# Layer-norm and RMS reciprocal square roots moved from a ScalarE/VectorE chain to GpSimd

A Trainium2 kernel in raw Bass, reviewed for correctness before it was run.

## The reference

~~~python
import numpy as np
import jax
import jax.numpy as jnp
def _softmax(x, axis=-1):
    return jax.nn.softmax(x, axis=axis)
def _gelu(x):
    return jax.nn.gelu(x, approximate=True)
def _silu(x):
    return jax.nn.silu(x)
def _sigmoid(x):
    return jax.nn.sigmoid(x)
def _layernorm(x, axis=-1, eps=1e-05):
    m = jnp.mean(x, axis=axis, keepdims=True)
    v = jnp.var(x, axis=axis, keepdims=True)
    return (x - m) / jnp.sqrt(v + eps)
def _scatter_add(tgt, idx, src, axis=0):
    return tgt.at[idx].add(src)
def _segment_sum(src, seg, n):
    return jax.ops.segment_sum(src, seg, n)
kernel_name = 'mk_prb_d1_jaxref_r8_b42707'
def setup_inputs(seed: int=0):
    np.random.seed(seed)
    _w = jnp.asarray
    def _L0_attn_setup():
        import jax, jax.numpy as jnp
        import numpy as np
        B, T, D, R = (4, 256, 128, 32)
        key = jax.random.key(seed)
        kx, ku = jax.random.split(key)
        x = jax.random.normal(kx, (B, T, D), dtype=jnp.float32)
        U = jax.random.normal(ku, (D, R), dtype=jnp.float32) * 0.05
        return {'x': x, 'U': U}
    _L0_attn_in = _L0_attn_setup()
    def _L0_ffn_setup():
        import jax, jax.numpy as jnp
        import numpy as np
        B, S, H = (4, 256, 128)
        E, K = (8, 2)
        I_R, I_S = (4 * H, 8 * H)
        CAP_FACTOR = 1.25
        SCALE = 1.0
        key = jax.random.key(seed)
        ks = jax.random.split(key, 9)
        std = 0.02
        return {'x': jax.random.normal(ks[0], (B, S, H), jnp.float32), 'router_w': std * jax.random.normal(ks[1], (E, H), jnp.float32), 'rg': std * jax.random.normal(ks[2], (E, H, I_R), jnp.float32), 'ru': std * jax.random.normal(ks[3], (E, H, I_R), jnp.float32), 'rd': std * jax.random.normal(ks[4], (E, I_R, H), jnp.float32), 'sg': std * jax.random.normal(ks[5], (H, I_S), jnp.float32), 'su': std * jax.random.normal(ks[6], (H, I_S), jnp.float32), 'sd': std * jax.random.normal(ks[7], (I_S, H), jnp.float32)}
    _L0_ffn_in = _L0_ffn_setup()
    _d = {'L0_attn_x': _L0_attn_in['x'], 'L0_attn_U': _L0_attn_in['U'], 'L0_ffn_router_w': _L0_ffn_in['router_w'], 'L0_ffn_rg': _L0_ffn_in['rg'], 'L0_ffn_ru': _L0_ffn_in['ru'], 'L0_ffn_rd': _L0_ffn_in['rd'], 'L0_ffn_sg': _L0_ffn_in['sg'], 'L0_ffn_su': _L0_ffn_in['su'], 'L0_ffn_sd': _L0_ffn_in['sd']}
    _x0 = _d['L0_attn_x']
    _d['L0_attn_x'] = jax.random.normal(jax.random.fold_in(jax.random.key(seed), 1), (4, 512, 128), dtype=_x0.dtype)
    del _x0
    return _d
def reference(L0_attn_x, L0_attn_U, L0_ffn_router_w, L0_ffn_rg, L0_ffn_ru, L0_ffn_rd, L0_ffn_sg, L0_ffn_su, L0_ffn_sd):
    def _L0_attn_ref(x, U):
        import jax, jax.numpy as jnp
        import numpy as np
        B, T, D, R = (4, 256, 128, 32)
        y = jnp.einsum('btd,dr->btr', x, U)
        n = jnp.sum(y * y, axis=-1)
        cross = jnp.einsum('btr,bjr->btj', y, y)
        dist_sq = n[:, :, None] + n[:, None, :] - 2.0 * cross
        attn = jax.nn.softmax(-dist_sq, axis=-1)
        return jnp.einsum('btj,bjd->btd', attn, x)
    def _L0_ffn_ref(x, router_w, rg, ru, rd, sg, su, sd):
        import jax, jax.numpy as jnp
        import numpy as np
        B, S, H = (4, 256, 128)
        E, K = (8, 2)
        I_R, I_S = (4 * H, 8 * H)
        CAP_FACTOR = 1.25
        SCALE = 1.0
        b, s, h = x.shape
        T = b * s
        capacity = max(int(CAP_FACTOR * T / E), 1)
        xf = x.reshape(T, h)
        eps = jnp.finfo(x.dtype).eps
        xn = xf * jax.lax.rsqrt(jnp.mean(xf * xf, axis=-1, keepdims=True) + eps)
        logits = xn @ router_w.T
        probs = jax.nn.softmax(logits, axis=-1)
        topk_p, topk_i = jax.lax.top_k(probs, K)
        rw = topk_p / jnp.sum(topk_p, axis=-1, keepdims=True)
        one_hot = jax.nn.one_hot(topk_i, E, dtype=x.dtype)
        mask = one_hot.sum(1)
        wdense = (one_hot * rw[..., None]).sum(1)
        sel = mask.T.astype(bool)
        order = jnp.argsort(~sel, axis=1, stable=True)
        dispatch = order[:, :capacity]
        count = sel.sum(axis=1)
        valid = (jnp.arange(capacity)[None, :] < count[:, None]).astype(x.dtype)
        xg = xf[dispatch]
        gate = jax.nn.silu(jnp.einsum('ech,ehi->eci', xg, rg))
        up = jnp.einsum('ech,ehi->eci', xg, ru)
        eout = jnp.einsum('eci,eih->ech', gate * up, rd)
        w = jnp.take_along_axis(wdense.T, dispatch, axis=1)
        contrib = eout * (w * valid)[..., None]
        routed = jnp.zeros_like(xf).at[dispatch.reshape(-1)].add(contrib.reshape(-1, h))
        shared = jax.nn.silu(x @ sg) * (x @ su) @ sd
        return shared + SCALE * routed.reshape(b, s, h)
    x = L0_attn_x
    xn = _layernorm(x, axis=-1)
    x = x + _L0_attn_ref(xn, L0_attn_U) + _L0_ffn_ref(xn, L0_ffn_router_w, L0_ffn_rg, L0_ffn_ru, L0_ffn_rd, L0_ffn_sg, L0_ffn_su, L0_ffn_sd)
    return x
_drawn_inputs = setup_inputs
def setup_inputs(seed=0):
    import zlib
    import numpy as np
    out = dict(_drawn_inputs(seed))
    spreads = {}
    factors = {'L0_attn_U': 8.0,
     'L0_ffn_router_w': 8.0,
     'L0_ffn_rg': 8.0,
     'L0_ffn_ru': 8.0,
     'L0_ffn_rd': 8.0,
     'L0_ffn_sg': 6.802,
     'L0_ffn_su': 6.762,
     'L0_ffn_sd': 6.765}
    for name, (base, spread) in spreads.items():
        noise = np.random.default_rng([zlib.crc32(name.encode()), seed]).standard_normal(out[name].shape)
        drawn = base * np.exp(spread * noise) if base else spread * noise
        out[name] = jnp.asarray(drawn.astype(out[name].dtype))
    for name, factor in factors.items():
        out[name] = (out[name] * factor).astype(out[name].dtype)
    return out
~~~

## The kernel before

This version passed the check below.

Parts that the change does not touch are left out, as marked.

~~~python
from contextlib import ExitStack
import concourse.bass as bass
from concourse import mybir
ALU = mybir.AluOpType
ACT = mybir.ActivationFunctionType
AX_X = mybir.AxisListType.X
F32 = mybir.dt.float32
F32R = mybir.dt.float32r
BF16 = mybir.dt.bfloat16
I32 = mybir.dt.int32
P = 128
LN_EPS = 1e-5
RMS_EPS = 1.1920928955078125e-07
CAP_FACTOR = 1.25
TOP_K = 2
def moe_attention_kernel(nc, x_in, U_in, rw_in, rg_in, ru_in, rd_in, sg_in, su_in, sd_in, out):
    B, S, D = x_in.shape
    R = U_in.shape[1]
    E, _, IR = rg_in.shape
    IS = sg_in.shape[1]
    assert D == P and S == 512 and R == 32 and TOP_K == 2
    T = B * S
    NT = T // P
    TG = S // P
    CAP = max(int(CAP_FACTOR * T / E), 1)
    CR = IR // P
    CS = IS // P
    NO_SLOT = E * CAP
    TAIL = CAP - 2 * P
    assert 0 < TAIL <= P and E <= 8
    PASSES = [(0,), (1, 2, 3)]
    pass_of = [i for i, gs in enumerate(PASSES) for _ in gs]
    assert len(pass_of) == B
    WARMING = 60
    EARLY = B - 1
    RW = D + 2
    XB = 5
    ON_DVE = [2, 3, 2, 2]
    ON_POOL = [1, 0, 1, 1]
    by_pool = [sum(ON_POOL[:g + 1]) for g in range(B)]
    WIDE = range(1, EARLY)
    NR = slice(3 * R, 3 * R + 4 * B)
    SPREAD = ()
    ORDER = [("block", b, c) for b in range(EARLY) for c in range(CS)]
    for e in range(E):
        ORDER += [("expert", e, c) for c in range(CR)]
        if e in SPREAD:
            ORDER.append(("block", B - 1, SPREAD.index(e)))
    ORDER += [("block", B - 1, c) for c in range(len(SPREAD), CS)]
    at = {chunk: q for q, chunk in enumerate(ORDER)}
    FIRST = at["block", WIDE[0], 0]
    SPLIT = [q for q, (kind, i, _) in enumerate(ORDER) if kind == "expert" or i in WIDE]
    nth_split = {q: w for w, q in enumerate(SPLIT)}
    PARTS = 4
    LAG = 3
    JOBS = [("block", b) for b in WIDE] + [("expert", e) for e in range(E)]
    END = at["expert", E - 1, CR - 1]
    CLOSE = END + 2
# ... lines 59 to 72 left out
    DVE_WEIGHTS = 5
    DVE_DOWN_WEIGHTS = 4
    EW = 5
    RD = 4
    slots_dram = nc.dram_tensor("slots_dram", (E * CAP, RW), F32).ap()
    routed_dram = nc.dram_tensor("routed_dram", (2 * T, D), F32).ap()
# ... lines 79 to 81 left out
    with ExitStack() as ctx:
        def sb(name, shape, dt=F32):
            return ctx.enter_context(nc.sbuf_tensor(name, shape, dt))
        def sem(name):
            return ctx.enter_context(nc.semaphore(name))
# ... lines 87 to 107 left out
        seg = sb("seg", [P, E * NT])
        place_i = sb("place_i", [P, 2, NT], I32)
        later = sb("later", [P, NT])
        later_i = sb("later_i", [P, NT], I32)
        slot0_i = sb("slot0_i", [P, E, NT], I32)
        assert CAP % (2 * R) == 0 and (E - 1) * CAP < 256 * 2 * R
        slot0 = sb("slot0", [P, E, NT], BF16)
        half = sb("half", [P, 4 * B])
        rw_raw = sb("rw_raw", [E, D])
        U_raw = sb("U_raw", [P, R])
        UW_hi = sb("UW_hi", [P, 3 * R + E], F32R)
        UW_lo = sb("UW_lo", [P, 3 * R + E], F32R)
        U_hi, U_lo = [t[:, 0:3 * R].rearrange("p (j r) -> p j r", j=3) for t in (UW_hi, UW_lo)]
        rw_hi, rw_lo = [t[:, 3 * R:3 * R + E] for t in (UW_hi, UW_lo)]
        yL = sb("yL", [P, T], F32R)
        yR = sb("yR", [P, T], F32R)
        rden = sb("rden", [P, NT])
        stats = sb("stats", [P, NT, 6])
        mv = sb("mv", [P, NT, 2])
        ve = sb("ve", [P, 2, NT])
        root = sb("root", [P, 2, NT])
        nw_a = sb("nw_a", [P, 2, NT])
        nw_b = sb("nw_b", [P, 2, NT])
        nw_c = sb("nw_c", [P, 2, NT])
        rstd = sb("rstd", [P, 2, NT])
        nmr = sb("nmr", [P, NT])
        std = sb("std", [P, NT])
        rms = sb("rms", [P, NT])
        z = sb("z", [P, NT, E])
        z2 = sb("z2", [P, NT, E])
        key = sb("key", [P, NT, E])
        chosen = sb("chosen", [P, 2, NT, E])
        sel = sb("sel", [P, NT, E], BF16)
        m1 = sb("m1", [P, NT])
        m2 = sb("m2", [P, NT])
        experts = sb("experts", [P, 2, NT])
        i1, i2 = experts[:, 0, :], experts[:, 1, :]
        ends = sb("ends", [P, 2, NT])
        gap = sb("gap", [P, NT])
        e2 = sb("e2", [P, NT])
        th = sb("th", [P, NT])
        incl = sb("incl", [P, E, NT])
        pos = sb("pos", [P, E, NT])
        over = sb("over", [P, 2, NT])
# ... lines 152 to 187 left out
        with ExitStack() as room:
            probs = room.enter_context(nc.sbuf_tensor("probs", [P, 2, TG, S], F32))
            ysq = room.enter_context(nc.sbuf_tensor("ysq", [P, S], F32))
            norm_parts = room.enter_context(nc.sbuf_tensor("norm_parts", [P, S], F32R))
            lgT = room.enter_context(nc.sbuf_tensor("lgT", [P, S], F32))
        with ExitStack() as room:
            ew_more = room.enter_context(nc.sbuf_tensor("ew_more", [P, 2, 2, 2, IR], F32R))
            rd_more = room.enter_context(nc.sbuf_tensor("rd_more", [P, 2, 2, CR, D], F32R))
        with ExitStack() as room:
            routed = room.enter_context(nc.sbuf_tensor("routed", [P, 2, NT, D], F32))
        bank = [ctx.enter_context(nc.psum_tensor(f"bank{i}", [P, 512], F32)) for i in range(8)]
# ... lines 199 to 208 left out
        LR = slice(3 * R, 3 * R + E)
        FIRST_BANKS = [(0, 1), (2, 3), (4, 5), (6, 7), (1, 2), (1, 2), (3, 0), (1, 2)]
        assert len(FIRST_BANKS) == FIRST
        y_kept = turned_out
        BEGUN = 7
        AHEAD = 4
# ... lines 215 to 222 left out
        lg_ps = bank[0][:, :].rearrange("p (j g i) -> p j g i", j=TG, g=B)[:, :, :, 0:E]
        rank_cols = slice(NT * 2 * E, NT * 3 * E)
        rank_ps = bank[0][:, rank_cols].rearrange("p (e t) -> p e t", e=E)
        tot_ps = bank[0][:, NT * 3 * E:NT * 4 * E]
        x_in_s = [sem(f"x_loaded{g}") for g in range(B)]
        x_second_half = sem("x_second_half")
        rw_loaded, U_loaded = sem("rw_loaded"), sem("U_loaded")
        sw_loaded = [sem(f"sw_loaded{h}") for h in range(CS // 2)]
        sd_loaded = sem("sd_loaded")
        ew_loaded = [sem(f"ew_loaded{i}") for i in range(2)]
        rd_loaded = [sem(f"rd_loaded{i}") for i in range(2)]
        xg_loaded = [sem(f"xg_loaded{i}") for i in range(XB)]
        xg_padded = sem("xg_padded")
        slots_emptied = sem("slots_emptied")
        scattered = sem("scattered")
        eo_written = [sem(f"eo_written{i}") for i in range(2)]
        routed_loaded = [[sem(f"routed_loaded{k}{g}") for g in range(B)] for k in range(2)]
        row2_copied = sem("row2_copied")
        routed_zeroed = sem("routed_zeroed")
        out_written = sem("out_written")
        pool_step = sem("pool_step")
        ids_set, ident_set, consts = sem("ids_set"), sem("ident_set"), sem("consts")
        fill_set, fill_zeroed = sem("fill_set"), sem("fill_zeroed")
        ones_set, slot0_set = sem("ones_set"), sem("slot0_set")
        dve_step = sem("dve_step")
        ve_ready = sem("ve_ready")
        root_ready = sem("root_ready")
        rstd_ready, nmr_ready = sem("rstd_ready"), sem("nmr_ready")
        xn_ready = sem("xn_ready")
        xn_ready_act, xn_ready_pool = sem("xn_ready_act"), sem("xn_ready_pool")
        lgT_zeroed = sem("lgT_zeroed")
        rw_turned, rw_hi_s, rw_ready = sem("rw_turned"), sem("rw_hi_s"), sem("rw_ready")
        U_hi_s, U_ready = sem("U_hi_s"), sem("U_ready")
        xnT_turned, xnT_hi_s, xnT_ready = sem("xnT_turned"), sem("xnT_hi_s"), sem("xnT_ready")
        lgT_copied, lg_done = sem("lgT_copied"), sem("lg_done")
        y_kept_s = sem("y_kept_s")
        second_ready, later_ready, ends_ready = sem("second_ready"), sem("later_ready"), sem("ends_ready")
        y_done, y_hi_s, y_ready = sem("y_done"), sem("y_hi_s"), sem("y_ready")
        ysq_ready, n_done, nhi_ready = sem("ysq_ready"), sem("n_done"), sem("nhi_ready")
        norm_split, yL_ready = sem("norm_split"), sem("yL_ready")
        y_lo_s, first_yR = sem("y_lo_s"), sem("first_yR")
        rms_ready, logits_read = sem("rms_ready"), sem("logits_read")
        m2_ready, e2_asked, e2_ready = sem("m2_ready"), sem("e2_asked"), sem("e2_ready")
        sel_ready, rank_done = sem("sel_ready"), sem("rank_done")
        pos_ready = sem("pos_ready")
        slots_ready = sem("slots_ready")
        score_done, prob_ready = sem("score_done"), sem("prob_ready")
# ... lines 270 to 294 left out
        def _(sp):
# ... lines 296 to 309 left out
            def load_shared(h, first, last):
                cols = slice(2 * P * first, 2 * P * last)
                sp.dma_start(sw_raw[:, 0, cols], sg_in[:, cols]).then_inc(sw_loaded[h], 16)
                sp.dma_start(sw_raw[:, 1, cols], su_in[:, cols]).then_inc(sw_loaded[h], 16)
# ... lines 314 to 388 left out
        def _(pool):
            steps = [0]
            def after(ins):
                steps[0] += 1
                ins.then_inc(pool_step, 1)
                pool.wait_ge(pool_step, steps[0])
            G = nc.gpsimd
            G.iota(fill[:, 1:2].bitcast(I32), pattern=[[0, 1]], base=2 * T, channel_multiplier=0
# ... lines 397 to 399 left out
            G.iota(e_ids_i[:, :], pattern=[[1, E]], base=0, channel_multiplier=0).then_inc(ids_set, 1)
            G.memset(minus_ones[:, :], -1.0)
            after(G.memset(ones_f[:, :], 1.0))
            G.affine_select(out=ident[:, :], in_=ones_f[:, :], compare_op=ALU.is_equal,
                            fill=0.0, base=0, pattern=[[-1, P]], channel_multiplier=1).then_inc(ident_set, 1)
            G.affine_select(out=tri[:, :], in_=minus_ones[:, :], compare_op=ALU.is_ge,
                            fill=0.0, base=0, pattern=[[-1, P]], channel_multiplier=1)
            pool.wait_ge(ident_set, 1)
            rows = ident[:, NR].rearrange("p (i k) -> p i k", k=2)
            G.tensor_tensor(row_pairs[:, :], rows[:, :, 0], rows[:, :, 1], ALU.add)
            los = ident[:, NR].rearrange("p (i k) -> p i k", k=4)
            after(G.tensor_tensor(lo_rows[:, :], los[:, :, 1], los[:, :, 2], ALU.add))
            after(G.tensor_tensor(lo_pairs[:, :], lo_rows[:, 0:2], lo_rows[:, 2:4], ALU.add))
            after(G.tensor_tensor(minus_lo[:, :], lo_pairs[:, 0:1], lo_pairs[:, 1:2], ALU.add))
            G.tensor_scalar(minus_lo[:, :], minus_lo[:, :], -1.0, None, ALU.mult)
            G.affine_select(out=seg[:, :].rearrange("p (e t) -> p e t", e=E),
                            in_=ones_f[:, 0:E * NT].rearrange("p (e t) -> p e t", e=E),
                            compare_op=ALU.is_gt, fill=0.0, base=0,
                            pattern=[[0, E], [1, NT]], channel_multiplier=0).then_inc(consts, 1)
            pool.wait_ge(consts, 1)
            G.memset(xg[TAIL:P, :, 2, :], 0.0).then_inc(xg_padded, 1)
            pool.wait_ge(xg_padded, 1)
            G.memset(lgT[:, :], 0.0).then_inc(lgT_zeroed, 1)
            def split_shared(i):
                cols = slice(2 * P * i, 2 * P * (i + 1))
                pool.wait_ge(sw_hi_s, i + 1)
                G.tensor_tensor(sw_lo[:, :, cols], sw_raw[:, :, cols], sw_hi[:, :, cols].bitcast(F32),
                                ALU.subtract).then_inc(sw_ready, 1)
            def normalize(g):
                t = TG * g + ON_DVE[g]
                pool.wait_ge(rstd_ready, pass_of[g] + 1)
                G.tensor_scalar(xn[:, t, :], acc[:, t, :], mv[:, t, 0:1], rstd[:, 0, t:t + 1],
                                ALU.subtract, ALU.mult).then_inc(xn_ready_pool, 1)
            normalize(0)
            split_shared(0)
            split_shared(1)
            pool.wait_ge(U_hi_s, 1)
            pool.wait_ge(rstd_ready, len(PASSES))
            for j in range(3):
                last = G.tensor_tensor(U_lo[:, j, :], U_raw[:, :], U_hi[:, j, :].bitcast(F32), ALU.subtract)
            last.then_inc(U_ready, 1)
            pool.wait_ge(sw_ready_dve, 1)
            normalize(2)
            normalize(3)
            after(G.tensor_tensor(std[:, :], ve[:, 0, :], rstd[:, 0, :], ALU.mult))
            G.tensor_tensor(rms[:, :], std[:, :], rstd[:, 1, :], ALU.mult).then_inc(rms_ready, 1)
            split_shared(3)
            def route_places():
                pool.wait_ge(later_ready, 1)
                after(G.tensor_scalar(later_i[:, :], later[:, :], float(T), None, ALU.mult))
                G.tensor_tensor(row1[:, :, 1].bitcast(I32), place_i[:, 0, :], later_i[:, :], ALU.add)
                after(G.tensor_tensor(row2[:, :, 1].bitcast(I32), place_i[:, 1, :], later_i[:, :], ALU.subtract))
            def route_gap():
                pool.wait_ge(m2_ready, 1)
                after(G.tensor_tensor(gap[:, :], m2[:, :], m1[:, :], ALU.subtract))
                G.tensor_scalar(gap[:, :], gap[:, :], -87.5, None, ALU.max).then_inc(e2_asked, 1)
            def route_weights():
                pool.wait_ge(e2_ready, 1)
                after(G.tensor_scalar(row1[:, :, 0], th[:, :], -0.5, 0.5, ALU.mult, ALU.add))
                after(G.tensor_tensor(row2[:, :, 0], row1[:, :, 0], e2[:, :], ALU.mult))
            route_gap()
            pool.wait_ge(second_ready, 1)
            G.tensor_scalar(ends[:, :, :], experts[:, :, :], float(CAP), float(CAP), ALU.mult, ALU.add
                            ).then_inc(ends_ready, 1)
            route_places()
            route_weights()
            pool.wait_ge(slots_emptied, 16)
            pool.wait_ge(xn_ready, B)
            pool.wait_ge(xn_ready_act, B)
            pool.wait_ge(xn_ready_pool, by_pool[B - 1])
            pool.wait_ge(row2_copied, 16)
            pool.wait_ge(slots_ready, 1)
            for t in range(NT):
                for k, row in enumerate((row1, row2)):
# ... lines 474 to 476 left out
            def split_weights(e):
                pool.wait_ge(ew_hi_s, 2 * (e + 1))
                hi, lo = weights_of(e)
                G.tensor_tensor(lo, ew_raw[:, e % 2, :, :], hi.bitcast(F32), ALU.subtract).then_inc(ew_split_pool, 1)
            def split_down_weights(e):
                pool.wait_ge(rd_hi_s, e + 1)
                hi, lo = down_weights_of(e)
                G.tensor_tensor(lo, rd_raw[:, e % 2, :, :], hi.bitcast(F32), ALU.subtract).then_inc(rd_split_pool, 1)
            def write_routed(e):
                pool.wait_ge(eo_ready, e + 1)
                for r in range(3):
                    n = P if r < 2 else TAIL
                    G.indirect_dma_start(
                        routed_dram, bass.IndirectOffsetOnAxis(xg[0:n, e % XB, r, 1:2].bitcast(I32), 0),
                        eo[0:n, e % 2, r, :], None,
                        bounds_check=2 * T - 1, oob_is_err=False).then_inc(eo_written[e % 2], 16)
            pool.wait_ge(routed_zeroed, 16)
            for e in range(E):
                if e + EW < E:
                    split_weights(e + EW)
                write_routed(e)
                if e + RD < E:
                    split_down_weights(e + RD)
        @block.scalar
        def _(act):
            C = nc.scalar
            def root_of(gs):
                ts = slice(TG * gs[0], TG * (gs[-1] + 1))
                act.wait_ge(ve_ready, pass_of[gs[0]] + 1)
                C.activation(root[:, :, ts], ve[:, :, ts], ACT.Sqrt, scale=0.25).then_inc(root_ready, 1)
            def normalize(g):
                act.wait_ge(nmr_ready, pass_of[g] + 1)
                for t in range(TG * g + ON_DVE[g] + ON_POOL[g], TG * g + TG):
                    last = C.activation(xn[:, t, :], acc[:, t, :], ACT.Identity, bias=nmr[:, t:t + 1],
                                        scale=rstd[:, 0, t:t + 1])
                last.then_inc(xn_ready_act, 1)
            def turned_hi(g):
                act.wait_ge(xnT_turned, g + 1)
                C.copy(xnT_hi[:, S * g:S * g + S], tokens_b[g][:, :]).then_inc(xnT_hi_s, 1)
            def y_hi(g):
                cols = slice(S * g, S * g + S)
                C.copy(yL[0:3 * R, cols], y_source(g)[0:3 * R, :])
                C.copy(yR[0:3 * R, cols], y_source(g)[0:3 * R, :]).then_inc(y_hi_s, 1)
            def keep_y():
                act.wait_ge(y_done, 3)
                C.copy(y_kept[0:3 * R, :], y_b[2][0:3 * R, :]).then_inc(y_kept_s, 1)
            def square_y(g):
                own, copy = slice(R * g, R * g + R), slice(R * min(g, 2), R * min(g, 2) + R)
                if g == 2:
                    act.wait_ge(y_kept_s, 1)
# ... lines 527 to 535 left out
            def n_left(g):
                act.wait_ge(norm_split, 1)
                C.activation(yL[NR, S * g:S * g + S], norm_parts[NR, :].bitcast(F32), ACT.Identity,
                             bias=first_two[g][NR, :], scale=last_two[g][NR, :]).then_inc(yL_ready, 1)
            def first_n_right():
                C.activation(yR[NR, 0:S], norm_parts[NR, :].bitcast(F32), ACT.Identity,
                             bias=last_two[0][NR, :], scale=first_two[0][NR, :]).then_inc(first_yR, 1)
            def exps(b, js=range(TG)):
                for j in js:
                    t = TG * b + j
                    act.wait_ge(score_done, t + 1)
                    if j == 0 and b >= 2:
                        act.wait_ge(att_done, 2 * (b - 1))
                    C.activation(probs[:, b % 2, j, :], bank[j][:, :], ACT.Exp, scale=2.0
                                 ).then_inc(prob_ready, 1)
            def silu_chunk(q):
# ... lines 552 to 572 left out
                    elif e >= 3:
                        act.wait_ge(att_done, 2 * B)
                C.copy(weights_of(e)[0][:, w, :], ew_raw[:, e % 2, w, :]).then_inc(ew_hi_s, 1)
            def round_down_weights(e):
                act.wait_ge(rd_loaded[e % 2], 16 * (e // 2 + 1))
                if e >= RD:
                    act.wait_ge(parts_used, nth_split[at["expert", e - RD, CR - 1]] + 1)
                elif e >= 2:
                    act.wait_ge(y_ready, B - 1)
                    act.wait_ge(lg_done, 1)
                C.copy(down_weights_of(e)[0], rd_raw[:, e % 2, :, :]).then_inc(rd_hi_s, 1)
            def slots_hi(e):
                act.wait_ge(xg_turned, e + 1)
                if e >= 2:
                    act.wait_ge(chunk_done, at["expert", e - 2, CR - 1] + 1)
                C.copy(xgT_hi[:, e % 2, :], turn_b[0][:, 0:CAP]).then_inc(xg_hi_s, 1)
            def round_shared(i):
                cols = slice(2 * P * i, 2 * P * (i + 1))
                act.wait_ge(sw_loaded[i], 32)
                C.copy(sw_hi[:, :, cols], sw_raw[:, :, cols]).then_inc(sw_hi_s, 1)
            root_of(PASSES[0])
            normalize(0)
            round_shared(0)
            turned_hi(0)
            round_shared(1)
            act.wait_ge(U_loaded, 16)
            for j in range(3):
                last = C.copy(U_hi[:, j, :], U_raw[:, :])
            last.then_inc(U_hi_s, 1)
            act.wait_ge(rw_turned, 1)
            C.copy(rw_hi, rw_ps).then_inc(rw_hi_s, 1)
            round_shared(2)
            root_of(PASSES[1])
            silu_chunk(0)
            normalize(1)
            silu_chunk(1)
            normalize(2)
            turned_hi(1)
            silu_chunk(2)
            normalize(3)
            silu_chunk(3)
            turned_hi(2)
            silu_chunk(4)
            turned_hi(3)
            round_shared(3)
            act.wait_ge(lgT_zeroed, 1)
            copy_logits(0)
            copy_logits(1)
            copy_logits(2)
            keep_y()
            silu_chunk(5)
            square_y(0)
            square_y(1)
# ... lines 626 to 633 left out
            C.activation(e2[:, :], gap[:, :], ACT.Exp)
            C.activation(th[:, :], gap[:, :], ACT.Tanh, scale=0.5).then_inc(e2_ready, 1)
            n_left(0)
            first_n_right()
# ... lines 638 to 649 left out
            C.copy(sd_hi, sd[:, :, :]).then_inc(sd_hi_s, 1)
            for q in range(FIRST, len(ORDER)):
                kind, i, c = ORDER[q]
                if job_after(q) is not None:
                    copy_out(job_after(q))
                silu_chunk(q)
                if q == CLOSE:
                    copy_out(len(JOBS) - 1)
                if q - 1 in nth_split:
                    split_hi(q - 1)
# ... lines 660 to 687 left out
        def _(dve):
            steps = [0]
            V = nc.vector
# ... lines 691 to 693 left out
            def settle():
                dve.wait_ge(dve_step, steps[0])
            def then(ins):
                mark(ins)
                settle()
# ... lines 699 to 710 left out
            V.tensor_copy(slot0[:, :, :], slot0_i[:, :, :]).then_inc(slot0_set, 1)
            def stats_of(g):
                dve.wait_ge(x_in_s[g], 16)
                for t in range(TG * g, TG * g + TG):
                    if t == 2:
                        dve.wait_ge(x_second_half, 16)
                    last = V.bn_stats(stats[:, t, :], acc[:, t, :])
                mark(last)
            def variances_of(gs):
                settle()
                ts = slice(TG * gs[0], TG * (gs[-1] + 1))
                for t in range(ts.start, ts.stop):
                    last = V.bn_aggr(mv[:, t, :], stats[:, t, :])
                then(last)
                V.tensor_scalar(ve[:, 0, ts], mv[:, ts, 1], LN_EPS, None, ALU.add)
                V.tensor_scalar(ve[:, 1, ts], mv[:, ts, 1], 1.0 + RMS_EPS, LN_EPS * RMS_EPS, ALU.mult, ALU.add
                                ).then_inc(ve_ready, 1)
            def split_router():
                dve.wait_ge(rw_hi_s, 1)
                V.tensor_tensor(rw_lo, rw_ps, rw_hi.bitcast(F32), ALU.subtract).then_inc(rw_ready, 1)
            def rstd_of(gs):
                ts = slice(TG * gs[0], TG * (gs[-1] + 1))
                n = pass_of[gs[0]] + 1
                dve.wait_ge(root_ready, n)
                then(V.reciprocal(nw_a[:, :, ts], root[:, :, ts]))
                then(V.tensor_tensor(nw_b[:, :, ts], nw_a[:, :, ts], ve[:, :, ts], ALU.mult))
                then(V.scalar_tensor_tensor(out=nw_c[:, :, ts], in0=nw_b[:, :, ts], scalar=0.25,
                                            in1=root[:, :, ts], op0=ALU.mult, op1=ALU.add))
                V.reciprocal(rstd[:, :, ts], nw_c[:, :, ts]).then_inc(rstd_ready, 1)
                dve.wait_ge(rstd_ready, n)
                V.scalar_tensor_tensor(out=nmr[:, ts], in0=mv[:, ts, 0], scalar=-1.0, in1=rstd[:, 0, ts],
                                       op0=ALU.mult, op1=ALU.mult).then_inc(nmr_ready, 1)
            def normalize(g):
                for t in range(TG * g, TG * g + ON_DVE[g]):
                    last = V.tensor_scalar(xn[:, t, :], acc[:, t, :], mv[:, t, 0:1], rstd[:, 0, t:t + 1],
                                           ALU.subtract, ALU.mult)
                last.then_inc(xn_ready, 1)
            def turned_lo(g):
                cols = slice(S * g, S * g + S)
                dve.wait_ge(xnT_hi_s, g + 1)
                V.tensor_tensor(xnT_lo[:, cols], tokens_b[g][:, :], xnT_hi[:, cols].bitcast(F32),
                                ALU.subtract).then_inc(xnT_ready, 1)
            def per_token(ap):
                return ap.rearrange("p (t o) -> p t o", o=1).to_broadcast([P, NT, E])
            ids = e_ids[:, :].rearrange("p (o e) -> p o e", o=1).to_broadcast([P, NT, E])
            def route_logits():
                dve.wait_ge(lg_done, 1)
                V.tensor_tensor(z[:, :, :].rearrange("p (g j) e -> p j g e", g=B),
                                lg_ps,
                                rms[:, :].rearrange("p (g j o) -> p j g o", g=B, o=1
                                                    ).to_broadcast([P, TG, B, E]), ALU.mult).then_inc(logits_read, 1)
                dve.wait_ge(logits_read, 1)
                mark(V.tensor_reduce(m1[:, :], z[:, :, :], AX_X, ALU.max))
            def route_first():
                settle()
                then(V.tensor_tensor(key[:, :, :], z[:, :, :], per_token(m1[:, :]), ALU.is_lt))
                then(V.scalar_tensor_tensor(out=z2[:, :, :], in0=key[:, :, :], scalar=float(E), in1=ids,
                                            op0=ALU.mult, op1=ALU.add))
                then(V.tensor_reduce(i1, z2[:, :, :], AX_X, ALU.min))
                mark(V.tensor_tensor(chosen[:, 0, :, :], ids, per_token(i1), ALU.is_equal))
            def route_next():
                settle()
                then(V.scalar_tensor_tensor(out=z2[:, :, :], in0=chosen[:, 0, :, :], scalar=-1e38, in1=z[:, :, :],
                                            op0=ALU.mult, op1=ALU.add))
                V.tensor_reduce(m2[:, :], z2[:, :, :], AX_X, ALU.max).then_inc(m2_ready, 1)
                dve.wait_ge(m2_ready, 1)
                mark(V.tensor_tensor(key[:, :, :], z2[:, :, :], per_token(m2[:, :]), ALU.is_lt))
            def route_second():
                settle()
                then(V.scalar_tensor_tensor(out=z2[:, :, :], in0=key[:, :, :], scalar=float(E), in1=ids,
                                            op0=ALU.mult, op1=ALU.add))
                V.tensor_reduce(i2, z2[:, :, :], AX_X, ALU.min).then_inc(second_ready, 1)
            def route_chosen():
                dve.wait_ge(second_ready, 1)
                then(V.tensor_tensor(chosen[:, 1, :, :], ids, per_token(i2), ALU.is_equal))
                V.tensor_tensor(sel[:, :, :], chosen[:, 0, :, :], chosen[:, 1, :, :], ALU.add
                                ).then_inc(sel_ready, 1)
            def route_order():
# ... lines 789 to 793 left out
            def route_slots():
                flat = lambda a: a.rearrange("p e t -> p (e t)")
                dve.wait_ge(rank_done, 1)
                then(V.tensor_tensor_scan(flat(incl[:, :, :]), seg[:, :], tot_ps, 0.0, ALU.mult, ALU.add))
                V.tensor_tensor(pos[:, :, :], incl[:, :, :], rank_ps, ALU.add).then_inc(pos_ready, 1)
                dve.wait_ge(pos_ready, 1)
                every = pos[:, :, :].rearrange("p e t -> p t e").rearrange("p (o t) e -> p o t e", o=1)
                then(V.tensor_tensor(pick[:, :, :, :], chosen[:, :, :, :], every.to_broadcast([P, 2, NT, E]), ALU.mult))
                then(V.tensor_reduce(slot_f[:, :, :], pick[:, :, :, :], AX_X, ALU.add))
                dve.wait_ge(ends_ready, 1)
                then(V.tensor_tensor(over[:, :, :], slot_f[:, :, :], ends[:, :, :], ALU.is_ge))
                V.scalar_tensor_tensor(out=slot_i[:, :, :], in0=over[:, :, :], scalar=float(NO_SLOT),
                                       in1=slot_f[:, :, :], op0=ALU.mult, op1=ALU.max).then_inc(slots_ready, 1)
            def y_lo(g):
                cols = slice(S * g, S * g + S)
                ps = y_source(g)
                dve.wait_ge(y_hi_s, g + 1)
# ... lines 811 to 814 left out
            def n_lo():
                dve.wait_ge(nhi_ready, 1)
                V.scalar_tensor_tensor(out=norm_parts[NR, :], in0=norm_parts[NR, :].bitcast(F32),
                                       scalar=minus_lo[NR, 0:1], in1=norm_b[NR, :],
                                       op0=ALU.mult, op1=ALU.add).then_inc(norm_split, 1)
            def n_right(g):
                dve.wait_ge(norm_split, 1)
                V.tensor_scalar(yR[NR, S * g:S * g + S], norm_parts[NR, :].bitcast(F32),
                                first_two[g][NR, :], last_two[g][NR, :], ALU.mult, ALU.add
                                ).then_inc(y_ready, 1)
            def add_attention(b, h):
                dve.wait_ge(att_done, 2 * b + h + 1)
                o = down_b[h][:, 0:2 * (D + 1)].rearrange("p (r c) -> p r c", r=2)
                t = TG * b + 2 * h
                then(V.reciprocal(rden[:, t:t + 2], o[:, :, D]))
                for r in range(2):
                    last = V.scalar_tensor_tensor(out=acc[:, t + r, :], in0=o[:, r, 0:D],
                                                  scalar=rden[:, t + r:t + r + 1], in1=acc[:, t + r, :],
                                                  op0=ALU.mult, op1=ALU.add)
                last.then_inc(att_added, 1)
            def mult_chunk(q):
# ... lines 836 to 839 left out
                hid = up[:, 0:n] if q in nth_split else hid_s[:, c, :]
                V.tensor_tensor(hid, up[:, 0:n], silu[:, q % 2, 0:n], ALU.mult).then_inc(hid_ready, 1)
            def split_lo(q):
                w, n = nth_split[q], width(q)
# ... lines 844 to 859 left out
            def block_sum(b):
# ... lines 861 to 867 left out
                a = acc[:, TG * b:TG * b + TG, :].rearrange("p t d -> p (t d)")
                V.tensor_tensor(a, source[:, :], a, ALU.add).then_inc(block_added, 1)
            def expert_out(e):
                dve.wait_ge(turned, JOBS.index(("expert", e)) + 1)
                if e >= 2:
                    dve.wait_ge(eo_written[e % 2], 48 * (e // 2))
                V.tensor_tensor(eo[:, e % 2, :, :], turn_b[1][:, 0:3 * D].rearrange("p (r d) -> p r d", r=3),
                                xg[:, e % XB, :, 0:1].to_broadcast([P, 3, D]), ALU.mult).then_inc(eo_ready, 1)
            def end_block_sum(h):
                dve.wait_ge(end_down, h + 1)
                t = TG * (B - 1) + 2 * h
                a = acc[:, t:t + 2, :].rearrange("p t d -> p (t d)")
                V.tensor_tensor(a, (turn_b[0], sums_b)[h][:, 0:2 * D], a, ALU.add).then_inc(block_added, 1)
            def add_routed(k, g):
                if g < B - 1:
                    dve.wait_ge(block_added, g + 1)
                dve.wait_ge(routed_loaded[k][g], 16)
                ts = slice(TG * g, TG * g + TG)
                V.tensor_tensor(acc[:, ts, :], routed[:, k, ts, :], acc[:, ts, :], ALU.add).then_inc(summed, 1)
            stats_of(0)
            variances_of(PASSES[0])
            rstd_of(PASSES[0])
            normalize(0)
            stats_of(1)
            stats_of(2)
            turned_lo(0)
            stats_of(3)
            variances_of(PASSES[1])
            split_router()
            rstd_of(PASSES[1])
            normalize(1)
            mult_chunk(0)
            third = slice(4 * P, 6 * P)
            dve.wait_ge(sw_hi_s, 3)
            V.tensor_tensor(sw_lo[:, :, third], sw_raw[:, :, third], sw_hi[:, :, third].bitcast(F32), ALU.subtract
                            ).then_inc(sw_ready_dve, 1)
            normalize(2)
            mult_chunk(1)
            normalize(3)
            turned_lo(1)
            mult_chunk(2)
            turned_lo(2)
            mult_chunk(3)
            turned_lo(3)
            mult_chunk(4)
            copy_last_logits()
            dve.wait_ge(rms_ready, 1)
            route_logits()
            mult_chunk(5)
            route_first()
# ... lines 918 to 936 left out
            for b in range(1, B):
                add_attention(b, 0)
                add_attention(b, 1)
                if b == B - 2:
                    dve.wait_ge(sd_hi_s, 1)
                    V.tensor_tensor(sd_lo, sd[:, :, :], sd_hi.bitcast(F32), ALU.subtract).then_inc(sd_split, 1)
            for q in range(FIRST, len(ORDER)):
                kind, i, c = ORDER[q]
                if q == at["block", B - 1, 0]:
# ... lines 946 to 991 left out
        def _(pe):
            M = nc.tensor.matmul
# ... lines 994 to 1021 left out
            def project(g):
                cols = slice(S * g, S * g + S)
                pe.wait_ge(xnT_ready, g + 1)
                if g == 0:
# ... lines 1026 to 1158 left out
            def down_end_block():
# ... lines 1160 to 1163 left out
                down_tile(first[:, 0:D], 0, range(CS - 2))
                pe.wait_ge(out_copied, len(JOBS))
                down_tile(second[:, 0:D], 2, range(CS - 2))
                pe.wait_ge(hid_ready, at["block", b, CS - 1] + 1)
# ... lines 1168 to 1259 left out
            attend(3, 1)
            for q in range(FIRST, len(ORDER)):
                kind, i, c = ORDER[q]
                if kind == "block":
# ... lines 1264 to 1268 left out
                if q == CLOSE:
                    turn_out(len(JOBS) - 1)
                elif job_after(q) is not None:
                    turn_out(job_after(q))
# ... lines 1273 to 1277 left out
_INS = ['L0_attn_x', 'L0_attn_U', 'L0_ffn_router_w', 'L0_ffn_rg', 'L0_ffn_ru', 'L0_ffn_rd',
        'L0_ffn_sg', 'L0_ffn_su', 'L0_ffn_sd']
_OUTS = [((4, 512, 128), 'float32')]
def kernel(**inputs):
# ... lines 1282 to 1287 left out
    for name in _INS:
        a = _np.ascontiguousarray(inputs[name])
        arrays[f"in_{name}_dram"] = a
        args.append(nc.dram_tensor(f"in_{name}_dram", a.shape, _mybir.dt.from_np(a.dtype), kind="ExternalInput").ap())
    for i, (shape, dtype) in enumerate(_OUTS):
        dt = _mybir.dt.from_np(_np.dtype(dtype))
        args.append(nc.dram_tensor(f"out_{i}_dram", shape, dt, kind="ExternalOutput").ap())
    moe_attention_kernel(nc, *args)
    r = _run(nc, [arrays], core_ids=[0])
    got = tuple(r.results[0][f"out_{i}_dram"] for i in range(len(_OUTS)))
    return got[0]
~~~

## The change

The two scale factors per token, `rstd[:, 0]` and `rstd[:, 1]`, are to come from a single GpSimd `pow` of `ve` with a constant tensor of -0.5. This replaces a ScalarE `Sqrt` followed by four VectorE steps of reciprocal and correction. It takes the square-root function off ScalarE, shortens VectorE's path to the first normalization, and frees the scratch tiles `root`, `nw_a`, `nw_b` and `nw_c`. VectorE keeps only the shift `nmr`, which ScalarE's normalization uses as its bias.

~~~diff
--- before.py
+++ after.py
@@ -124,12 +124,9 @@
         rden = sb("rden", [P, NT])
         stats = sb("stats", [P, NT, 6])
         mv = sb("mv", [P, NT, 2])
         ve = sb("ve", [P, 2, NT])
-        root = sb("root", [P, 2, NT])
-        nw_a = sb("nw_a", [P, 2, NT])
-        nw_b = sb("nw_b", [P, 2, NT])
-        nw_c = sb("nw_c", [P, 2, NT])
+        minus_half = sb("minus_half", [P, 2, NT])
         rstd = sb("rstd", [P, 2, NT])
         nmr = sb("nmr", [P, NT])
         std = sb("std", [P, NT])
         rms = sb("rms", [P, NT])
@@ -245,9 +242,9 @@
         fill_set, fill_zeroed = sem("fill_set"), sem("fill_zeroed")
         ones_set, slot0_set = sem("ones_set"), sem("slot0_set")
         dve_step = sem("dve_step")
         ve_ready = sem("ve_ready")
-        root_ready = sem("root_ready")
+        power_set = sem("power_set")
         rstd_ready, nmr_ready = sem("rstd_ready"), sem("nmr_ready")
         xn_ready = sem("xn_ready")
         xn_ready_act, xn_ready_pool = sem("xn_ready_act"), sem("xn_ready_pool")
         lgT_zeroed = sem("lgT_zeroed")
@@ -416,8 +413,9 @@
                             in_=ones_f[:, 0:E * NT].rearrange("p (e t) -> p e t", e=E),
                             compare_op=ALU.is_gt, fill=0.0, base=0,
                             pattern=[[0, E], [1, NT]], channel_multiplier=0).then_inc(consts, 1)
             pool.wait_ge(consts, 1)
+            G.memset(minus_half[:, :, :], -0.5).then_inc(power_set, 1)
             G.memset(xg[TAIL:P, :, 2, :], 0.0).then_inc(xg_padded, 1)
             pool.wait_ge(xg_padded, 1)
             G.memset(lgT[:, :], 0.0).then_inc(lgT_zeroed, 1)
             def split_shared(i):
@@ -429,13 +427,19 @@
                 t = TG * g + ON_DVE[g]
                 pool.wait_ge(rstd_ready, pass_of[g] + 1)
                 G.tensor_scalar(xn[:, t, :], acc[:, t, :], mv[:, t, 0:1], rstd[:, 0, t:t + 1],
                                 ALU.subtract, ALU.mult).then_inc(xn_ready_pool, 1)
+            def rstd_of(gs):
+                ts = slice(TG * gs[0], TG * (gs[-1] + 1))
+                pool.wait_ge(ve_ready, pass_of[gs[0]] + 1)
+                G.tensor_tensor(rstd[:, :, ts], ve[:, :, ts], minus_half[:, :, ts], ALU.pow).then_inc(rstd_ready, 1)
+            pool.wait_ge(power_set, 1)
+            rstd_of(PASSES[0])
             normalize(0)
             split_shared(0)
             split_shared(1)
+            rstd_of(PASSES[1])
             pool.wait_ge(U_hi_s, 1)
-            pool.wait_ge(rstd_ready, len(PASSES))
             for j in range(3):
                 last = G.tensor_tensor(U_lo[:, j, :], U_raw[:, :], U_hi[:, j, :].bitcast(F32), ALU.subtract)
             last.then_inc(U_ready, 1)
             pool.wait_ge(sw_ready_dve, 1)
@@ -499,12 +503,8 @@
                     split_down_weights(e + RD)
         @block.scalar
         def _(act):
             C = nc.scalar
-            def root_of(gs):
-                ts = slice(TG * gs[0], TG * (gs[-1] + 1))
-                act.wait_ge(ve_ready, pass_of[gs[0]] + 1)
-                C.activation(root[:, :, ts], ve[:, :, ts], ACT.Sqrt, scale=0.25).then_inc(root_ready, 1)
             def normalize(g):
                 act.wait_ge(nmr_ready, pass_of[g] + 1)
                 for t in range(TG * g + ON_DVE[g] + ON_POOL[g], TG * g + TG):
                     last = C.activation(xn[:, t, :], acc[:, t, :], ACT.Identity, bias=nmr[:, t:t + 1],
@@ -589,9 +589,8 @@
             def round_shared(i):
                 cols = slice(2 * P * i, 2 * P * (i + 1))
                 act.wait_ge(sw_loaded[i], 32)
                 C.copy(sw_hi[:, :, cols], sw_raw[:, :, cols]).then_inc(sw_hi_s, 1)
-            root_of(PASSES[0])
             normalize(0)
             round_shared(0)
             turned_hi(0)
             round_shared(1)
@@ -601,9 +600,8 @@
             last.then_inc(U_hi_s, 1)
             act.wait_ge(rw_turned, 1)
             C.copy(rw_hi, rw_ps).then_inc(rw_hi_s, 1)
             round_shared(2)
-            root_of(PASSES[1])
             silu_chunk(0)
             normalize(1)
             silu_chunk(1)
             normalize(2)
@@ -727,18 +725,11 @@
                                 ).then_inc(ve_ready, 1)
             def split_router():
                 dve.wait_ge(rw_hi_s, 1)
                 V.tensor_tensor(rw_lo, rw_ps, rw_hi.bitcast(F32), ALU.subtract).then_inc(rw_ready, 1)
-            def rstd_of(gs):
+            def shifts_of(gs):
                 ts = slice(TG * gs[0], TG * (gs[-1] + 1))
-                n = pass_of[gs[0]] + 1
-                dve.wait_ge(root_ready, n)
-                then(V.reciprocal(nw_a[:, :, ts], root[:, :, ts]))
-                then(V.tensor_tensor(nw_b[:, :, ts], nw_a[:, :, ts], ve[:, :, ts], ALU.mult))
-                then(V.scalar_tensor_tensor(out=nw_c[:, :, ts], in0=nw_b[:, :, ts], scalar=0.25,
-                                            in1=root[:, :, ts], op0=ALU.mult, op1=ALU.add))
-                V.reciprocal(rstd[:, :, ts], nw_c[:, :, ts]).then_inc(rstd_ready, 1)
-                dve.wait_ge(rstd_ready, n)
+                dve.wait_ge(rstd_ready, pass_of[gs[0]] + 1)
                 V.scalar_tensor_tensor(out=nmr[:, ts], in0=mv[:, ts, 0], scalar=-1.0, in1=rstd[:, 0, ts],
                                        op0=ALU.mult, op1=ALU.mult).then_inc(nmr_ready, 1)
             def normalize(g):
                 for t in range(TG * g, TG * g + ON_DVE[g]):
@@ -885,17 +876,17 @@
                 ts = slice(TG * g, TG * g + TG)
                 V.tensor_tensor(acc[:, ts, :], routed[:, k, ts, :], acc[:, ts, :], ALU.add).then_inc(summed, 1)
             stats_of(0)
             variances_of(PASSES[0])
-            rstd_of(PASSES[0])
+            shifts_of(PASSES[0])
             normalize(0)
             stats_of(1)
             stats_of(2)
             turned_lo(0)
             stats_of(3)
             variances_of(PASSES[1])
             split_router()
-            rstd_of(PASSES[1])
+            shifts_of(PASSES[1])
             normalize(1)
             mult_chunk(0)
             third = slice(4 * P, 6 * P)
             dve.wait_ge(sw_hi_s, 3)
~~~

## The check

The check is the build for the chip, then a run in the instruction-level simulator with its race detector on. The run must end, and the outputs must be finite and agree with the reference within bounds. The ways it can end:

A. it passes
B. a data race: two accesses to the same memory (SBUF, PSUM or DRAM) that nothing orders, a PSUM bank conflict among them
C. a semaphore race: a wait that different increments can meet, or an increment or clear that is not ordered with a wait and can change what the wait sees
D. deadlock or hang: instructions wait on each other for ever, whether the build finds the cycle, the simulator stops, or the run times out
E. NaN or inf turns up in an output or on the way
F. wrong values: finite, but they differ from the reference by more than the check allows
G. a read of memory that was never written or still holds another tile's data, or an access out of bounds
H. the build refuses the kernel: no space, an operand or instruction that the hardware rules do not allow, or a check of the builder such as low-precision accumulation
I. the chip stops the program with an error

## The review, before the run

**Value computed.** The old chain took `root` = 0.5·sqrt(ve), `nw_a` = 2/sqrt(ve), `nw_b` = 2·sqrt(ve), and `nw_c` = 0.25·`nw_b` + `root` = sqrt(ve). Its `rstd` was therefore 1/sqrt(ve). The new `ALU.pow` with -0.5 gives the same number for both halves. `ve` is a variance plus a positive constant, near 1 for these inputs, so no NaN or inf arises. An error in `rstd` scales a token's eight logits together, so the top-2 order hardly depends on it.

**`minus_half`.** It is written by `G.memset(minus_half[:, :, :], -0.5).then_inc(power_set, 1)`. `pool.wait_ge(power_set, 1)` stands before the first `rstd_of`. The Trainium skill's GPSIMD page says consecutive Pool instructions do not order the cores against each other; this explicit wait settles that.

**`ve`.** VectorE writes both halves, and the second write carries `ve_ready`. Pool waits for `pass_of[gs[0]] + 1`, which is 1 and then 2. ScalarE used the same counts on the same pair of writes before. VectorE's pass-1 writes come after `shifts_of(PASSES[0])`, which waits for Pool's first `pow`, so `ve` is not rewritten under a read.

**`rstd`.** Pool is now the only writer.
- Increments are one per pass, two in all.
- VectorE waits for 1 and 2 in `shifts_of`, before `nmr` and its own `normalize`.
- ScalarE waits on `nmr_ready`, which VectorE raises after waiting on `rstd_ready`, so it is ordered transitively.
- Pool waits on `rstd_ready` in its own `normalize`.
- Pass 1 writes columns 4 to 15 of each half, while pass-0 readers use columns 0 to 3 of half 0.

**The removed `pool.wait_ge(rstd_ready, len(PASSES))`.** `std` and `rms` read all of `rstd`. Before them stand `normalize(2)` and `normalize(3)`, and each waits for `rstd_ready` at 2, so the read stays covered. The old wait also ordered `U_lo` after `split_router`. `U_lo` fills columns 0:96 of `UW_lo` and `rw_lo` fills 96:104, so the bytes are disjoint. `rw_lo` has its own semaphore, `rw_ready`.

**`mv` and `acc` on Pool and ScalarE.** `bn_aggr` is settled by `then(last)` before `ve` is computed. VectorE waits for `x_in_s` and `x_second_half` before that, so `ve_ready` and `nmr_ready` carry both orders.

**Deadlock.** Pool's second `rstd_of` stands behind `split_shared(1)`.
- `split_shared(1)` needs `sw_hi_s` at 2, from ScalarE's `round_shared(1)`.
- That stands behind `turned_hi(0)`, which needs the pass-0 tokens normalized, and Pool's share of those is already done.
- `ve_ready` at 2 needs `turned_lo(0)`, which also needs only `turned_hi(0)`.
- `split_router` needs `rw_hi_s`, which does not depend on pass 1.
- ScalarE reaches `normalize(1)` after `silu_chunk(0)`, as before. No cycle appears, and `U_ready` is no longer held back by `split_router`.

**Orders ScalarE and VectorE lost.** Between the old `root_of(PASSES[1])` and `normalize(1)`, ScalarE runs only `silu_chunk(0)`, which reads PE's chunk 0. That chunk needs the split tokens of batch 0, so the loss of the `ve_ready` wait is harmless. VectorE's later reads of ScalarE results have explicit waits: `rw_hi_s`, `sw_hi_s` at 3, and `xnT_hi_s`.

**VectorE step counts.** `mark` and `settle` count dynamically. The dropped `then` calls ordered only the scratch tiles that are gone.

**Space.** Four tiles of 128 bytes per partition go and one comes. The three overlaid `room` stacks keep their relative layout. None of the code shown still uses a removed name.

**Least trusted place.** It is the instruction `G.tensor_tensor(..., ALU.pow)`. No line in the earlier version uses `pow`, so its acceptance on GpSimd by the build and its accuracy in the simulator rest on that one call. All operands are fp32 in SBUF and of one shape, `[P, 2, 4]` or `[P, 2, 12]`. A full tensor of exponents instead of an immediate suggests a form chosen to suit the engine.

A 0.80, B 0.04, C 0.01, D 0.02, E 0.01, F 0.03, G 0.01, H 0.07, I 0.01

Forecast: A

## The result

The version failed with a data race.

~~~text
RaceCondition: Serialization hazard (Pool instruction with Q7 core 4 writing SBUF partitions 64-79 then Pool instruction with Q7 core 0 writing SBUF partitions 64-79): the earlier instruction is Pool instruction #20 and engine Pool is only synchronized with Pool instructions through #19 when the current instruction issues; two Q7 cores both reading, or both writing, the same 16 SBUF partitions at the same time can corrupt data and hang the Pool engine (seen on trn2 hardware). Make the Pool engine wait for the earlier instruction's completion before it issues the current one.
Earlier instruction:
I-179 :  PL Memset wait:S[consts]>=1 out=[dt.float32@minus_half_set:[[32, 128], [1, 32]]] mode=Const constant=3204448256  update:S[power_set]++1
Current instruction:
I-180 :  PL Memset out=[dt.float32@xg_set+125060:[[1950, 64], [390, 5], [1, 130]]] mode=Const constant=0  update:S[xg_padded]++1
~~~

## The repair

A later version passed the same check. Against the failing version:

~~~diff
--- before.py
+++ after.py
@@ -409,36 +409,36 @@
             after(G.tensor_tensor(lo_pairs[:, :], lo_rows[:, 0:2], lo_rows[:, 2:4], ALU.add))
             after(G.tensor_tensor(minus_lo[:, :], lo_pairs[:, 0:1], lo_pairs[:, 1:2], ALU.add))
             G.tensor_scalar(minus_lo[:, :], minus_lo[:, :], -1.0, None, ALU.mult)
             G.affine_select(out=seg[:, :].rearrange("p (e t) -> p e t", e=E),
                             in_=ones_f[:, 0:E * NT].rearrange("p (e t) -> p e t", e=E),
                             compare_op=ALU.is_gt, fill=0.0, base=0,
                             pattern=[[0, E], [1, NT]], channel_multiplier=0).then_inc(consts, 1)
             pool.wait_ge(consts, 1)
             G.memset(minus_half[:, :, :], -0.5).then_inc(power_set, 1)
+            pool.wait_ge(power_set, 1)
             G.memset(xg[TAIL:P, :, 2, :], 0.0).then_inc(xg_padded, 1)
             pool.wait_ge(xg_padded, 1)
             G.memset(lgT[:, :], 0.0).then_inc(lgT_zeroed, 1)
             def split_shared(i):
                 cols = slice(2 * P * i, 2 * P * (i + 1))
                 pool.wait_ge(sw_hi_s, i + 1)
                 G.tensor_tensor(sw_lo[:, :, cols], sw_raw[:, :, cols], sw_hi[:, :, cols].bitcast(F32),
                                 ALU.subtract).then_inc(sw_ready, 1)
             def normalize(g):
                 t = TG * g + ON_DVE[g]
                 pool.wait_ge(rstd_ready, pass_of[g] + 1)
                 G.tensor_scalar(xn[:, t, :], acc[:, t, :], mv[:, t, 0:1], rstd[:, 0, t:t + 1],
                                 ALU.subtract, ALU.mult).then_inc(xn_ready_pool, 1)
             def rstd_of(gs):
                 ts = slice(TG * gs[0], TG * (gs[-1] + 1))
                 pool.wait_ge(ve_ready, pass_of[gs[0]] + 1)
                 G.tensor_tensor(rstd[:, :, ts], ve[:, :, ts], minus_half[:, :, ts], ALU.pow).then_inc(rstd_ready, 1)
-            pool.wait_ge(power_set, 1)
             rstd_of(PASSES[0])
             normalize(0)
             split_shared(0)
             split_shared(1)
             rstd_of(PASSES[1])
             pool.wait_ge(U_hi_s, 1)
             for j in range(3):
                 last = G.tensor_tensor(U_lo[:, j, :], U_raw[:, :], U_hi[:, j, :].bitcast(F32), ALU.subtract)
             last.then_inc(U_ready, 1)
~~~

## Which parts matter

Each of these was run through the same check:

- only the part of the repair at lines 418 to 418 (from `G.memset(xg[TAIL:P, :, 2, :], 0.0).then_inc(xg_padded, 1)`) of the failing version: passed the check
- only the part of the repair at lines 435 to 435 (from `pool.wait_ge(power_set, 1)`) of the failing version: failed with a data race, as before

## Why

The fault lies in where the new memset was put and where its wait was put. The changed code issues these on Pool, in this order:

- `pool.wait_ge(consts, 1)`
- `G.memset(minus_half[:, :, :], -0.5).then_inc(power_set, 1)`
- `G.memset(xg[TAIL:P, :, 2, :], 0.0).then_inc(xg_padded, 1)`
- `pool.wait_ge(xg_padded, 1)`

The wait on `power_set` comes only later, just before `rstd_of(PASSES[0])`. Nothing stands between the two memsets.

The two memsets write different tensors, and the message does not say that they share a byte. The hazard is about which Q7 core serves which partitions. `minus_half` starts at partition 0 and covers 128 partitions. By the message, core 4 writes its partitions 64-79.

For the second memset, `CAP` is int(1.25 · 2048 / 8) = 320, so `TAIL` is 320 − 256 = 64. The printed access pattern agrees: its offset 125060 is 64 · 1950 + 260, which is partition 64 and row 2 of 130 elements. The message has core 0 writing partitions 64-79 in this instruction. The cores are thus counted from the instruction's start partition.

Core 0 can finish its share of `minus_half` (partitions 0-15) and start on the `xg` memset at partition 64. Core 4 may still be writing `minus_half` there. That is two cores writing the same 16 partitions with no order between them. It matches "Q7 core 4 writing SBUF partitions 64-79 then Pool instruction with Q7 core 0 writing SBUF partitions 64-79".

The message says Pool is synchronized only through #19 and that the earlier memset is #20. In code order the instruction just before #20 is the `affine_select` that fills `seg` and raises `consts`. In the version before, the `consts` wait stood directly before the `xg` memset and covered the Pool instructions up to and including that `affine_select`. The new memset slipped in after that wait, so the wait no longer reached the last instruction.

The repair adds `pool.wait_ge(power_set, 1)` between the two memsets. Pool then issues the `xg` memset only after all eight cores have finished `minus_half`. This cures the fault rather than hiding it, because the two instructions can no longer overlap. The run with only the repair's part at line 418, which is this added wait, passed.

The other half of the repair removes the later `pool.wait_ge(power_set, 1)`. That run alone failed with the data race as before, so the removal has no part in the cure. Once the earlier wait exists, the later one is redundant for the `pow`, since Pool has already waited.

The rest of the change is not implicated: the `ALU.pow` on Pool, the dropped ScalarE and VectorE steps, and the dropped wait on `rstd_ready`. The repair keeps all of it and passes.

Moving the `minus_half` memset after `pool.wait_ge(xg_padded, 1)` would leave the `consts` wait covering the `xg` memset, as before the change. It would also put two memsets that both start at partition 0 next to each other. This is not run.

## On a chip

By the tool message, two Q7 cores writing the same 16 partitions at once can corrupt data and hang the Pool engine, and it says this was seen on trn2 hardware. The Trainium skill's "GPSIMD Engine Reference" supports the mechanism, since a core starts its share of the next Pool instruction while others still work on the previous one, but what it reports measured is stale reads, not this pair of writes. No run shown tells whether this particular pair would overlap on a chip.

## The review in hindsight

The step that went wrong is the paragraph on `minus_half`: "The Trainium skill's GPSIMD page says consecutive Pool instructions do not order the cores against each other; this explicit wait settles that." The right fact was in hand but was applied only to the data dependence from the memset to the `pow`. The review says nothing of the instruction issued next, as if two Pool instructions on different tensors needed no order.

The code held two signs. `TAIL` is 320 − 256 = 64, so `G.memset(xg[TAIL:P, :, 2, :], 0.0)` starts at partition 64 between two instructions that start at 0. In the version before, that memset had a wait on either side, `pool.wait_ge(consts, 1)` and `pool.wait_ge(xg_padded, 1)`. The `consts` wait comes from filling `seg`, which the memset of `xg` does not use. A wait with no data to protect should have raised the question of what it guards and whether the inserted line falls outside it. That the cores are counted from the start partition, and that the rule covers writes to different tensors, is shown only by the tool message.

The place named as least trusted, `ALU.pow` on Pool, proved sound: the repaired version keeps it and passes. The checks of `rstd`, `ve` and the removed wait were not contradicted.

## What to carry to other kernels

When an instruction is inserted on Pool, look at its neighbours in issue order as well as at the readers of its result. If the start partitions differ, a different Q7 core may serve the same 16 partitions; where it does and the two instructions both write, or both read, those partitions, Pool must wait for the first to complete, even when the tensors are different. A wait that protects no visible data may be guarding just this, so check whether a new instruction placed between that wait and the instruction it covers needs a wait of its own, as the repair gave it.
